# A change to a kernel

A Trainium2 kernel in raw Bass. Each change is traced through the code before it is run; then its result is given, and at the end why.

## The inputs

From the reference program:

~~~python
kernel_name = 'mk_pixart_resid_d4_seqx_r8_5deb8b'
~~~

The reference program's inputs, by name, type and shape:

~~~text
x: float32 [4, 512, 128]
ctx_1024: float32 [4, 77, 128]
condB_tau: float32 [4]
fside_BxS2_0: float32 [4, 77]
condB_pt: float32 [4]
_lenS2: int32 [4]
L0_xcond_Wq: float32 [128, 128]
L0_xcond_bq: float32 [128]
L0_xcond_Wk: float32 [128, 128]
L0_xcond_bk: float32 [128]
L0_xcond_Wv: float32 [128, 128]
L0_xcond_bv: float32 [128]
L0_xcond_Wo: float32 [128, 128]
L0_xcond_bo: float32 [128]
L0_ffn_router_w: float32 [128, 16]
L0_ffn_router_b: float32 [16]
L0_ffn_w1: float32 [16, 128, 256]
L0_ffn_b1: float32 [16, 256]
L0_ffn_w2: float32 [16, 256, 128]
L0_ffn_b2: float32 [16, 128]
L1_xcond_Wq: float32 [128, 128]
L1_xcond_bq: float32 [128]
L1_xcond_Wk: float32 [128, 128]
L1_xcond_bk: float32 [128]
L1_xcond_Wv: float32 [128, 128]
L1_xcond_bv: float32 [128]
L1_xcond_Wo: float32 [128, 128]
L1_xcond_bo: float32 [128]
L1_ffn_Wr: float32 [128, 8]
L1_ffn_br: float32 [8]
L1_ffn_W1: float32 [8, 128, 256]
L1_ffn_b1: float32 [8, 256]
L1_ffn_W2: float32 [8, 256, 128]
L1_ffn_b2: float32 [8, 128]
L2_xcond_W_a: float32 [128, 128]
L2_xcond_W_c: float32 [128, 256]
L2_ffn_in_proj_w: float32 [384, 128]
L2_ffn_in_proj_b: float32 [384]
L2_ffn_out_w: float32 [128, 128]
L2_ffn_out_b: float32 [128]
L2_ffn_ln1_g: float32 [128]
L2_ffn_ln1_b: float32 [128]
L2_ffn_router_w: float32 [8, 128]
L2_ffn_router_b: float32 [8]
L2_ffn_w1: float32 [8, 128, 128]
L2_ffn_b1: float32 [8, 128]
L2_ffn_w2: float32 [8, 128, 128]
L2_ffn_b2: float32 [8, 128]
L2_ffn_ln2_g: float32 [128]
L2_ffn_ln2_b: float32 [128]
L3_xcond_Wq: float32 [128, 128]
L3_xcond_bq: float32 [128]
L3_xcond_Wk: float32 [128, 128]
L3_xcond_bk: float32 [128]
L3_xcond_Wv: float32 [128, 128]
L3_xcond_bv: float32 [128]
L3_xcond_Wo: float32 [128, 128]
L3_xcond_bo: float32 [128]
L3_ffn_gate_w: float32 [16, 128]
L3_ffn_gate_bias: float32 [16]
L3_ffn_w1: float32 [16, 64, 128]
L3_ffn_w2: float32 [16, 128, 64]
L3_ffn_w3: float32 [16, 64, 128]
L3_ffn_ws1: float32 [64, 128]
L3_ffn_ws2: float32 [128, 64]
L3_ffn_ws3: float32 [64, 128]
~~~

## The kernel

This version passes the check below. Parts that the changes do not touch are left out, as marked.

~~~python
from contextlib import ExitStack
import numpy as np
import concourse.bass as bass
from concourse import mybir
from concourse.alu_op_type import AluOpType as ALU
F32 = mybir.dt.float32
BF16 = mybir.dt.bfloat16
U32 = mybir.dt.uint32
I32 = mybir.dt.int32
ACT = mybir.ActivationFunctionType
AX = mybir.AxisListType
P = 128
NB = 4
SQ = 512
TPB = SQ // P
NT = NB * TPB
SK = 77
CK = NB * SK
NH = 16
DK = P // NH
NG = 4
HPG = NH // NG
PAIRS = NH // 2
EPS = 1e-5
# ... lines 25 to 31 stand in the diff
        "front": (1, 0, 2), "R": (3, 3, 3), "CT": (7, 6, 7), "Q": (2, 3, 3), "stats+": (0, 6, 0),
        "norm+": (0, 7, 0), "front+": (0, 0, 1), "stats": (0, 0, 0), "norm": (0, 1, 0)},
    1: {"front": (2, 0, 4), "R": (6, 6, 6), "CT": (14, 12, 14), "M0": (0, 0, 0), "M1": (2, 2, 0),
        "M2": (4, 4, 0), "M3": (6, 6, 0), "MT": (10, 6, 14), "Q": (4, 5, 5), "stats+": (0, 12, 0),
        "norm+": (0, 14, 0), "front+": (0, 0, 2), "stats": (0, 0, 0), "norm": (0, 1, 0)},
    2: {"M0": (0, 0, 0), "M1": (1, 1, 0), "M2": (2, 2, 0), "M3": (3, 3, 0), "MT": (5, 3, 7),
        "front": (1, 0, 2), "R": (3, 3, 3), "CT": (7, 6, 7), "Q": (2, 3, 3), "stats+": (0, 6, 0),
        "norm+": (0, 7, 0), "front+": (0, 0, 1), "stats": (0, 0, 0), "norm": (0, 1, 0)},
    3: {"front": (1, 0, 2), "R": (3, 3, 3), "CT": (7, 6, 7), "LE": (2, 4, 2), "LS0": (3, 4, 5),
        "LN0": (0, 6, 0), "LT0": (7, 0, 7), "LS1": (0, 1, 2), "LN1": (0, 3, 0), "LT1": (4, 0, 5),
        "LS2": (3, 4, 5), "LN2": (0, 6, 0), "LT2": (7, 0, 7), "stats": (0, 0, 0), "norm": (0, 1, 0),
        "LC0": (1, 0, 2), "LO0": (3, 5, 4), "LC1": (6, 0, 6), "LO1": (7, 7, 7)},
    5: {"front": (1, 0, 2), "R": (3, 3, 3), "CT": (7, 6, 7), "M0": (0, 0, 0), "M1": (1, 1, 0),
        "M2": (2, 2, 0), "M3": (3, 3, 0), "MT": (5, 3, 7), "Q": (2, 3, 3), "stats+": (0, 6, 0),
# ... lines 46 to 56 left out
EXPERTS = {1: 16, 3: 8, 5: 8, 7: 16}
HIDDEN_CHUNKS = {1: 2, 3: 2, 5: 1}
GLU_PAIRS = 9
# ... lines 60 to 68 left out
for _name, _n in (("ident", 128), ("head_mask", HPG), ("low_rows", 1), ("high_rows", 1), ("pick_head", NH),
# ... lines 70 to 78 left out
WIDE = ("wide0", "wide1")
SMALL = ("small0", "small1")
# ... lines 81 to 84 left out
class Slots:
    def __init__(self, made, read):
        self.made, self.read = made, read
# ... lines 88 to 97 left out
    def before(self, job):
        slot, n = self.where[job]
        return (self.read[slot], n - 1) if n > 1 else None
    def is_made(self, job):
        slot, n = self.where[job]
        return self.made[slot], n
    def is_read(self, job):
        slot, n = self.where[job]
        return self.read[slot], n
    def bank(self, job):
        return BANK[self.where[job][0]]
def build(nc, A, out):
    with ExitStack() as ctx:
        def sb(name, shape, dt=F32):
            return ctx.enter_context(nc.sbuf_tensor("s_" + name, shape, dt))
        def sem(name):
            return ctx.enter_context(nc.semaphore(name))
        PS = ctx.enter_context(nc.psum_tensor("psum_all", [P, 8, 512], F32))
        X = sb("x_resid", [P, NT, P])
        XN = sb("x_normed", [P, NT, P])
        XT = sb("x_turned", [P, NB, SQ])
# ... lines 119 to 125 left out
        w1 = {1: arena[:, 0:4096].rearrange("p (e h) -> p e h", e=16)}
        w2 = {1: arena[:, 4096:8192].rearrange("p (e c d) -> p e c d", e=16, c=2)}
        w1[3] = sb("w1_3", [P, 8, 256])
        w2[3] = sb("w2_3", [P, 8, 2, P])
        w1[5] = sb("w1_5", [P, 8, P])
        w2[5] = sb("w2_5", [P, 8, 1, P])
        w1[7], w3_7, w2[7] = (arena[:, 1152 * j:1152 * j + 1152].rearrange("p (e c) -> p e c", e=GLU_PAIRS)
                              for j in range(3))
        b2 = {1: sb("b2_1", [16, P]), 3: sb("b2_3", [8, P]), 5: sb("b2_5", [8, P])}
        router = sb("router", [P, 16 + 8 + 8 + 16])
        rw = {1: router[:, 0:16], 3: router[:, 16:24], 5: router[:, 24:32], 7: router[:, 32:48]}
        wloc = sb("wloc", [P, 3, P])
        win5 = sb("win5", [P, 4 * P])
# ... lines 139 to 146 stand in the diff
        rstd = sb("rstd", [P, 2, TPB])
        mhalf = sb("minus_half", [P, TPB])
        KS1 = sb("ks1", [P, NH, CK], BF16)
        KS2 = sb("ks2", [P, NH, CK], BF16)
        att = sb("att", [P, 6, SQ])
        spare = att[:, :, :].rearrange("p a b -> p (a b)")
        kf, kr = spare[:, 0:CK], spare[:, CK:2 * CK]
        kparts = spare[:, 2 * CK:2 * CK + 3 * CK // 2].bitcast(BF16).rearrange("p (j s) -> p j s", j=3)
        KB = spare[:, 1078:1078 + 3 * HPG * CK // 2].bitcast(BF16).rearrange("p (j h s) -> p j h s", j=3, h=HPG)
        keep = spare[:, 0:CK].rearrange("p (b s) -> p b s", b=NB)
        negm = spare[:, CK:2 * CK].rearrange("p (b s) -> p b s", b=NB)
        Eloc = spare[:, 2 * CK:3 * CK]
        Gc = spare[0:SK, 3 * CK:3 * CK + NB * P].rearrange("p (b d) -> p b d", b=NB)
# ... lines 160 to 162 left out
        QS = 3
# ... lines 164 to 167 left out
        T2 = sb("t2", [P, QS, NG, SQ], BF16)
# ... lines 169 to 172 left out
        HS = 3
        hT = sb("hT", [P, HS, 2, SQ])
        Eexp = hT[0:SK, :, :, :]
        gl = hT
        PROD = (arena[:, 6144:8192], hT[:, 0:2, :, :].rearrange("p a b c -> p (a b c)"))
        drow = hT[0:1, 0, :, :].rearrange("p a b -> p (a b)")[:, 0:3 * CK].rearrange("p (j s) -> p j s", j=3)
        dparts = hT[0:1, 1, 0, 0:3 * CK // 2].bitcast(BF16).rearrange("p (j s) -> p j s", j=3)
        LPT = T1[:, 0:2, :, :].rearrange("p a b c -> p (a b c)").bitcast(F32).rearrange("p (b c) -> p b c", b=NB)
        LS = (T2[:, 0:2, :, :].rearrange("p a b c -> p (a b c)").bitcast(F32)[:, 0:NB * TPB * SK]
# ... lines 182 to 199 left out
        ident = consts[:, 0:128]
# ... lines 201 to 226 left out
        s_ones = sem("dve_consts_ready")
        s_delta = sem("delta_parts_ready")
        s_drow = sem("delta_rows_placed")
        s_kb = sem("k_blocks_ready")
        s_ks1 = [sem(f"ks1_placed{a}") for a in range(3)]
        s_ks = [sem(f"ks2_placed{a}") for a in range(3)]
        s_v2 = sem("v2_ready")
        s_q3 = sem("q_parts_ready")
        s_t1 = [sem(f"t1_placed{u}") for u in range(12)]
        s_t2 = [sem(f"t2_placed{u}") for u in range(12)]
        s_nmx = sem("max_ready")
        s_prod = sem("att_out_ready")
        s_lr = sem("logits_ready")
        s_le = sem("logit_exps_ready")
        s_cw = sem("combine_ready")
        s_sil = sem("silu_ready")
        s_glu = sem("glu_hidden_ready")
        s_lg = sem("gauss_arg_ready")
        s_ge = sem("gauss_ready")
        s_gc = sem("gauss_context_ready")
        s_ls = sem("local_scores_ready")
        s_lx = sem("local_exps_ready")
        s_lp = sem("local_probs_ready")
        s_p5 = sem("qk_products_ready")
        s_s5 = sem("mha_shifted_ready")
# ... lines 252 to 258 stand in the diff
        s_dve = [sem(f"dve_chain{i}") for i in range(NL + 1)]
        s_pv = sem("values_summed")
        s_yglu = sem("glu_summed")
        units = [(L, b) for L in range(NL) for b in range(NB)]
        attn_units = [(L, b) for L, b in units if LAYERS[L] == ATTN]
        n_attn = {u: i for i, u in enumerate(attn_units)}
        moe_units = [(L, b) for L, b in units if LAYERS[L] in (MOE, MHA, GLU)]
        n_moe = {u: i for i, u in enumerate(moe_units)}
        exp_units = [u for u in moe_units if LAYERS[u[0]] == MOE]
        n_exp = {u: i for i, u in enumerate(exp_units)}
        def steps_of(L):
            return PAIRS if LAYERS[L] == ATTN else GLU_PAIRS if LAYERS[L] == GLU else EXPERTS[L]
        def following(u):
            L, b = u
            if b < NB - 1:
                return (L, b + 1)
            return (L + 1, 0) if L + 1 < NL and LAYERS[L + 1] not in (LOCAL, MHA) else None
# ... lines 276 to 310 left out
        for L, b in units:
# ... lines 312 to 337 left out
        def _(pe):
            def start(job, kind):
                slots.take(job, kind)
                w = slots.before(job)
                if w:
                    pe.wait_ge(*w)
                return slots.bank(job)
            def finish(job, ins):
                ins.then_inc(slots.is_made(job)[0], 1)
            def have(job):
                pe.wait_ge(*slots.is_read(job))
            def turn(job, src, ready, value):
                pe.wait_ge(ready, value)
                k = start(job, SMALL)
                for i in range(TPB):
                    mm = pe.transpose(PS[:, k, 128 * i:128 * i + 128], src[:, i, :], ident)
                finish(job, mm)
            def front(L, b):
                turn(("T", L, b), XN[:, TPB * b:TPB * b + TPB, :], s_xn, n_in[L, b])
            def keys(a):
# ... lines 358 to 361 left out
                k = start(("K", a), SMALL)
                finish(("K", a), pe.matmul(PS[:, k, 0:CK], wattn[:, a, 1, :], ctxT[:, :], start=True, stop=True))
            def values(a):
                k = start(("V", a), SMALL)
                for b in range(NB):
                    mm = pe.matmul(PS[0:SK, k, 128 * b:128 * b + 128], ctxT[:, SK * b:SK * b + SK],
                                   wattn[:, a, 2, :], start=True, stop=True)
                finish(("V", a), mm)
# ... lines 370 to 372 left out
            def project_q(L, b):
                have(("T", L, b))
                k = start(("Q", L, b), SMALL)
                finish(("Q", L, b), pe.matmul(PS[:, k, :], wattn[:, ATTN_NO[L], 0, :], XT[:, b, :],
                                              start=True, stop=True))
            def max_scores(L, b, i, groups=range(NG)):
# ... lines 379 to 384 left out
                for g in groups:
                    k = start(("M", L, b, i, g), SMALL)
                    o = PS[:, k, 0:HPG * SK].rearrange("p (h s) -> p h s", h=HPG)
                    finish(("M", L, b, i, g),
                           pe.matmul(o, T1[:, u % QS, g, 128 * i:128 * i + 128],
                                     KS1[:, HPG * g:HPG * g + HPG, SK * b:SK * b + SK], start=True, stop=True))
            def turn_max(L, b):
                u = n_attn[L, b]
                pe.wait_ge(s_nmx, u + 1)
                k = start(("MT", L, b), SMALL)
                for i in range(TPB):
                    mm = pe.transpose(PS[0:2 * NH, k, 128 * i:128 * i + 128], nmx2[:, u % 2, i, :], ident)
                finish(("MT", L, b), mm)
            def attn_unit(L, b, hook):
                u = n_attn[L, b]
                def scores(p):
                    k = start(("S", L, b, p), WIDE)
                    for y in range(2):
# ... lines 403 to 406 left out
                        mm = pe.matmul(PS[0:SK, k + y, :], KS2[:, h, keys], T2[:, u % QS, h // HPG, :],
                                       start=False, stop=True)
                    finish(("S", L, b, p), mm)
                have(("MT", L, b))
# ... lines 411 to 416 left out
                for p in range(PAIRS):
                    if p % 2:
# ... lines 419 to 421 left out
                        have(("S", L, b, p - 1))
                        have(("S", L, b, p))
                        for j in range(HPG):
                            mm = pe.matmul(PS[32 * j:32 * j + 32, k, :], V2[:, b, HPG * g + j, :],
                                           Eexp[:, (PAIRS * u + p - 1 + j // 2) % ES, j % 2, :],
                                           start=(g % 2 == 0), stop=(g % 2 == 1))
                        if g % 2:
                            finish(("PV", L, b, g // 2), mm)
                        else:
                            mm.then_inc(s_pv, 1)
# ... lines 432 to 435 left out
            def attn_out(L, b):
                pe.wait_ge(s_prod, n_attn[L, b] + 1)
                k = start(("O", L, b), SMALL)
                for i in range(TPB):
                    mm = pe.matmul(PS[:, k, 128 * i:128 * i + 128], att[:, 5, 128 * i:128 * i + 128],
                                   wattn[:, ATTN_NO[L], 3, :], start=True, stop=True)
                finish(("O", L, b), mm)
            def route(L, b):
                have(("T2" if LAYERS[L] == MHA else "T", L, b))
                if (L, b) == (1, 0):
                    pe.wait_ge(s_w["a"], 16 * 3)
                k = start(("R", L, b), SMALL)
                for i in range(TPB):
                    mm = pe.matmul(PS[:, k, 16 * i:16 * i + EXPERTS[L]], XT[:, b, 128 * i:128 * i + 128], rw[L],
                                   start=True, stop=True)
                finish(("R", L, b), mm)
            def turn_combine(L, b):
                n = n_moe[L, b]
                pe.wait_ge(s_cw, n + 1)
                k = start(("CT", L, b), SMALL)
                for i in range(TPB):
                    if LAYERS[L] == GLU:
                        mm = pe.transpose(PS[0:64, k, 128 * i:128 * i + 128], c7[:, b % 2, i, :], ident)
                    else:
                        mm = pe.transpose(PS[0:EXPERTS[L], k, 128 * i:128 * i + 128],
                                          C[:, TPB * b + i, 0:EXPERTS[L]], ident)
                finish(("CT", L, b), mm)
            def moe_unit(L, b, hook):
                E, NC = EXPERTS[L], HIDDEN_CHUNKS[L]
                pe.wait_ge(s_w[f"m{L}"], 16 * 3)
                def hidden(e):
                    k = start(("H", L, b, e), WIDE)
                    for c in range(NC):
                        mm = pe.matmul(PS[:, k + c, :], w1[L][:, e, 128 * c:128 * c + 128], XT[:, b, :],
                                       start=True, stop=True)
                    finish(("H", L, b, e), mm)
                hidden(0)
                have(("CT", L, b))
                k = start(("B2", L, b), ACC)
                for i in range(TPB):
                    mm = pe.matmul(PS[:, k, 128 * i:128 * i + 128], cT[0:E, b % 2, 128 * i:128 * i + 128],
                                   b2[L][:, :], start=True, stop=True)
                finish(("B2", L, b), mm)
                for e in range(E):
# ... lines 480 to 482 left out
                    have(("H", L, b, e))
                    hs = (E * b + e) % HS
                    for i in range(TPB):
                        for c in range(NC):
                            mm = pe.matmul(PS[:, k, 128 * i:128 * i + 128],
                                           hT[:, hs, c, 128 * i:128 * i + 128],
                                           w2[L][:, e, c, :], start=(c == 0), stop=(c == NC - 1))
                    finish(("Y", L, b, e), mm)
                    hook(e)
            def glu_unit(L, b, hook):
                pe.wait_ge(s_w["m7"], 16 * 3)
                pe.wait_ge(s_pick, 2)
                def hidden(p):
                    k = start(("H", L, b, p), WIDE)
                    pe.matmul(PS[:, k, :], w1[7][:, p, :], XT[:, b, :], start=True, stop=True)
                    finish(("H", L, b, p),
                           pe.matmul(PS[:, k + 1, :], w3_7[:, p, :], XT[:, b, :], start=True, stop=True))
                    have(("CT", L, b))
                    k = start(("CB", L, b, p), SMALL)
                    finish(("CB", L, b, p), pe.matmul(PS[:, k, :], pick7[:, 128 * p:128 * p + 128],
# ... lines 503 to 505 left out
                for p in range(GLU_PAIRS):
# ... lines 507 to 510 left out
                    have(("CB", L, b, p))
                    for i in range(TPB):
                        mm = pe.matmul(PS[:, k, 128 * i:128 * i + 128], gl[:, (GLU_PAIRS * b + p) % 3, 1, 128 * i:128 * i + 128],
                                       w2[7][:, p, :], start=(p == 0 and i == 0), stop=(p == GLU_PAIRS - 1),
                                       skip_group_check=True)
                    if p == GLU_PAIRS - 1:
                        finish(("Y", L, b), mm)
                    else:
                        mm.then_inc(s_yglu, 1)
                    hook(p)
            def turn_context():
                pe.wait_ge(s_w["loc"], 16 * 2)
                pe.wait_ge(s_lg, 1)
                k = start(("E4",), SMALL)
                finish(("E4",), pe.matmul(PS[:, k, 0:CK], wloc[:, 0, :], ctxT[:, :], start=True, stop=True))
            def local_scores(L, b):
                have(("T", L, b))
                have(("E4",))
                k = start(("LS", b), SMALL)
                for i in range(TPB):
                    mm = pe.matmul(PS[:, k, SK * i:SK * i + SK], XT[:, b, 128 * i:128 * i + 128],
                                   Eloc[:, SK * b:SK * b + SK], start=True, stop=True)
                finish(("LS", b), mm)
            def turn_local(L, b):
                pe.wait_ge(s_lp, b + 1)
                k = start(("LT", b), SMALL)
                for i in range(TPB):
                    mm = pe.transpose(PS[0:SK, k, 128 * i:128 * i + 128], LS[:, b, i, :], ident)
                finish(("LT", b), mm)
            def local_context(L, b):
                pe.wait_ge(s_gc, 1)
                have(("LT", b))
                k = start(("LC", b), SMALL)
                finish(("LC", b), pe.matmul(PS[:, k, :], Gc[:, b, :], LPT[0:SK, b, :], start=True, stop=True))
            def local_out(L, b):
                have(("LC", b))
                k = start(("LO", b), SMALL)
                for i in range(TPB):
                    o = PS[:, k, 128 * i:128 * i + 128]
                    pe.matmul(o, local_ctx[:, b, 128 * i:128 * i + 128], wloc[:, 1, :], start=True, stop=False)
                    mm = pe.matmul(o, XT[:, b, 128 * i:128 * i + 128], wloc[:, 2, :], start=False, stop=True)
                finish(("LO", b), mm)
# ... lines 553 to 556 left out
                    front(L + 1, b)
                turn_local(L, NB - 1)
                for b in range(LOCAL_EARLY, NB):
                    local_context(L, b)
                for b in range(LOCAL_EARLY, NB):
                    local_out(L, b)
                for b in range(LOCAL_EARLY, NB):
                    front(L + 1, b)
            def mha_layer(L):
                pe.wait_ge(s_w["m5"], 16 * 3)
                for b in range(NB):
                    have(("T", L, b))
                for i in range(TPB):
                    for b in range(NB):
# ... lines 571 to 583 stand in the diff
                                       hT[:, b % HS, b // HS, 128 * i:128 * i + 128],
                                       win5[:, 3 * P:4 * P], start=True, stop=True)
                    finish(("AO", b), mm)
                    if b == NB - 2:
                        mha_front(L, 0)
                route(L, 0)
                turn_combine(L, 0)
            def mha_front(L, b):
                turn(("T2", L, b), H5[:, TPB * b:TPB * b + TPB, :], s_h5, b + 1)
            def stage_of(stage, L, b):
                if stage in ("stats", "norm"):
                    pass
                elif stage == "keys":
                    pe.wait_ge(s_c, 16 * 2)
# ... lines 598 to 644 left out
        def _(dve):
# ... lines 646 to 648 left out
            def link(ins):
                j = stage[0]
                count[j] += 1
                ins.then_inc(s_dve[j], 1)
                dve.wait_ge(s_dve[j], count[j])
            def made(job):
                dve.wait_ge(*slots.is_made(job))
                return slots.bank(job)
            def read(job, ins):
                ins.then_inc(slots.is_read(job)[0], 1)
# ... lines 659 to 683 left out
            def front_stats(L, b):
                if L == 0:
                    dve.wait_ge(s_x[b], 16)
                norm_stats("in", L, b, tiles(X, b))
            def front_apply(L, b):
                norm_apply("in", L, b, tiles(X, b), tiles(XN, b))
# ... lines 690 to 698 left out
            def keys(a):
                k = made(("K", a))
                read(("K", a), dve.tensor_scalar(kf[:, :], PS[:, k, 0:CK], col(f"bk{a}"), None, ALU.add))
# ... lines 702 to 714 left out
            def values(a):
                k = made(("V", a))
# ... lines 717 to 719 left out
                for half in range(2):
                    for sub in range(2):
                        hs = slice(8 * half + 4 * sub, 8 * half + 4 * sub + 4)
                        c0 = 16 * half + 8 * sub
                        for b in range(NB):
                            ins = dve.tensor_tensor(V2[:, b, hs, c0:c0 + DK], v[:, b, hs, :], bias[:, hs, :], ALU.add)
                read(("V", a), ins)
# ... lines 727 to 742 left out
            def max_scores(L, b, i):
# ... lines 744 to 746 left out
                for g in range(NG):
                    job = ("M", L, b, i, g)
                    k = made(job)
                    read(job, dve.tensor_reduce(nmx[:, u % 2, i, HPG * g:HPG * g + HPG],
                                                PS[:, k, 0:HPG * SK].rearrange("p (h s) -> p h s", h=HPG),
                                                AX.X, ALU.max, negate=True))
# ... lines 753 to 760 left out
            def join_heads(L, b):
# ... lines 762 to 765 left out
                k = made(jb)
                dve.scalar_tensor_tensor(att[:, 2, :], PS[:, k, :], low, att[:, 0, :], ALU.mult, ALU.add)
                read(jb, dve.scalar_tensor_tensor(att[:, 3, :], PS[:, k, :], high, att[:, 1, :], ALU.mult, ALU.add))
# ... lines 769 to 774 left out
            def add_out(L, b):
                k = made(("O", L, b))
                dve.wait_ge(s_bo, n_attn[L, b] + 1)
                x = tiles(X, b)
                read(("O", L, b), dve.tensor_tensor(x, PS[:, k, :].rearrange("p (i d) -> p i d", i=TPB), x, ALU.add))
# ... lines 780 to 792 left out
            def chosen(dst, K, n):
                io = const("iota16")[:, 0:n]
                for i in range(TPB):
                    ins = dve.tensor_tensor(oh[:, i, 0:K, 0:n], over(io, K), spread(if8[:, i, 0:K], n), ALU.is_equal)
                link(ins)
                for i in range(TPB):
                    ins = dve.tensor_reduce(dst[:, i, :], oh[:, i, 0:K, 0:n].rearrange("p k e -> p e k"), AX.X, ALU.add)
                link(ins)
            def logits_of(L, b):
                k = made(("R", L, b))
                E = EXPERTS[L]
                z = PS[:, k, 0:16 * TPB].rearrange("p (i e) -> p i e", i=TPB)[:, :, 0:E]
                read(("R", L, b), dve.tensor_tensor(lg[:, :, 0:E], z, over(row(f"rb{L}"), TPB), ALU.add))
                settled(("R", L, b))
                return lg[:, :, 0:E]
            def route_moe(L, b):
                E = EXPERTS[L]
# ... lines 810 to 825 left out
                link(dve.tensor_reduce(r1[:, 0, :], em if L == 1 else ex, AX.X, ALU.add))
# ... lines 827 to 829 left out
            def route_mha(L, b):
                E = EXPERTS[L]
# ... lines 832 to 839 left out
            def route_glu(L, b):
# ... lines 841 to 844 left out
                link(dve.tensor_tensor(s, sig, over(row("rb7"), TPB), ALU.add))
                link(dve.tensor_reduce(g8[:, :, 0:4], s.rearrange("p i (g e) -> p i g e", g=4), AX.X, ALU.max))
# ... lines 847 to 853 left out
                for i in range(TPB):
                    ins = dve.tensor_tensor(sm[:, i, :].rearrange("p (g e) -> p g e", g=4),
                                            s[:, i, :].rearrange("p (g e) -> p g e", g=4), spread(kg[:, i, :], 4), ALU.mult)
                link(ins)
                for i in range(TPB):
                    v = sm[:, i, :].rearrange("p (g e) -> p g e", g=4)
                    ins = dve.tensor_tensor(v, v, spread(kb[:, i, :], 4), ALU.add)
# ... lines 861 to 876 left out
            def moe_unit(L, b, hook):
                dst = H5 if L == 5 else X
                E = EXPERTS[L]
                k = made(("B2", L, b))
                d = tiles(dst, b)
                read(("B2", L, b), dve.tensor_tensor(d, PS[:, k, :].rearrange("p (i d) -> p i d", i=TPB), d, ALU.add))
                last = ("B2", L, b)
                for e in range(E):
                    k = made(("Y", L, b, e))
                    settled(last)
                    for i in range(TPB):
                        t = TPB * b + i
                        ins = dve.scalar_tensor_tensor(dst[:, t, :], PS[:, k, 128 * i:128 * i + 128],
                                                       C[:, t, e:e + 1], dst[:, t, :], ALU.mult, ALU.add)
                    last = ("Y", L, b, e)
                    read(last, ins)
                    hook(e)
                settled(last)
                if L == 5:
# ... lines 896 to 900 left out
                    link(dve.tensor_tensor(y, y, s, ALU.add))
                    link(dve.tensor_tensor(tiles(X, b), tiles(X, b), y, ALU.add))
            def glu_unit(L, b, hook):
                for p in range(GLU_PAIRS):
# ... lines 905 to 907 left out
                    k = made(("H", L, b, p))
                    read(("H", L, b, p), dve.tensor_tensor(gl[:, x, 0, :], PS[:, k + 1, :], gl[:, x, 0, :], ALU.mult))
                    settled(("H", L, b, p))
                    k = made(("CB", L, b, p))
                    if n >= 3:
                        glu_summed(dve, n - 3)
                    read(("CB", L, b, p), dve.tensor_tensor(gl[:, x, 1, :], PS[:, k, :], gl[:, x, 0, :], ALU.mult))
                    hook(p)
                k = made(("Y", L, b))
                x = tiles(X, b)
                read(("Y", L, b), dve.tensor_tensor(x, PS[:, k, :].rearrange("p (i d) -> p i d", i=TPB), x, ALU.add))
            def window_prep():
# ... lines 920 to 925 left out
                link(dve.tensor_scalar(lrow[:, 3, :], pt, WINDOW, None, ALU.add))
# ... lines 927 to 931 left out
                for b in range(NB):
                    ins = dve.scalar_tensor_tensor(keep[:, b, :], io, en[:, b:b + 1], negm[:, b, :], ALU.is_le, ALU.mult)
# ... lines 934 to 942 left out
            def local_scores(L, b):
                k = made(("LS", b))
                s = LS[:, b, :, :]
                read(("LS", b), dve.tensor_tensor(s, PS[:, k, 0:TPB * SK].rearrange("p (i s) -> p i s", i=TPB),
                                                  over(keep[:, b, :], TPB), ALU.mult))
                settled(("LS", b))
                link(dve.tensor_tensor(s, s, over(negm[:, b, :], TPB), ALU.add))
                link(dve.tensor_reduce(r1[:, 0, :], s, AX.X, ALU.max))
                dve.tensor_tensor(s, s, spread(r1[:, 0, :], SK), ALU.subtract).then_inc(s_ls, 1)
            def local_probs(L, b):
                s = LS[:, b, :, :]
                dve.wait_ge(s_lx, b + 1)
                link(dve.tensor_reduce(r1[:, 1, :], s, AX.X, ALU.add))
                link(dve.reciprocal(r1[:, 2, :], r1[:, 1, :]))
                dve.tensor_tensor(s, s, spread(r1[:, 2, :], SK), ALU.mult).then_inc(s_lp, 1)
            def local_add(L, b):
                dve.wait_ge(*slots.is_read(("LO", b)))
                x = tiles(X, b)
                link(dve.tensor_tensor(x, tiles(XN, b), x, ALU.add))
# ... lines 962 to 967 left out
                    front(L + 1, b)
                local_probs(L, NB - 1)
                for b in range(LOCAL_EARLY, NB):
                    local_add(L, b)
                    front_stats(L + 1, b)
                    if b > LOCAL_EARLY:
                        front_apply(L + 1, b - 1)
                front_apply(L + 1, NB - 1)
            def mha_layer(L):
                def project(i):
                    for b in range(NB):
                        k = made(("QKV", b, i))
                        read(("QKV", b, i), dve.tensor_tensor(QKV[:, b, i, :], PS[:, k, 0:3 * P], row("in_b"), ALU.add))
# ... lines 981 to 987 stand in the diff
                                  for x in range(3))
                    return sc4, mx, sm, rs
                def scores(j):
                    sc4, mx, _, _ = parts(j)
                    dve.wait_ge(s_p5, j + 1)
                    link(dve.tensor_reduce(m5[:, j % 2, 0, :], PROD[j % 2].rearrange("p (x d) -> p x d", d=DK), AX.X, ALU.add))
                    link(dve.tensor_reduce(mx, sc4.rearrange("p t s h -> p t h s"), AX.X, ALU.max))
                    for t in range(NB):
                        ins = dve.tensor_tensor(sc4[:, t, :, :], sc4[:, t, :, :], over(mx[:, t, :], NB), ALU.subtract)
                    ins.then_inc(s_s5, 1)
                def probs(j):
                    sc4, _, sm, rs = parts(j)
                    dve.wait_ge(s_e5, j + 1)
                    link(dve.tensor_reduce(sm, sc4.rearrange("p t s h -> p t h s"), AX.X, ALU.add))
                    link(dve.reciprocal(rs, sm))
                    for t in range(NB):
                        ins = dve.tensor_tensor(sc4[:, t, :, :], sc4[:, t, :, :], over(rs[:, t, :], NB), ALU.mult)
                    ins.then_inc(s_pr5, 1)
# ... lines 1006 to 1023 stand in the diff
                project(2)
                project(3)
                for j in range(TPB):
                    probs(j)
                    if j + 1 < TPB:
                        scores(j + 1)
                    weighted_values(j)
                def finish_h(b):
                    h = tiles(H5, b)
                    norm_apply("ln1", L, b, h, h)
                    link(dve.tensor_tensor(h, h, over(row("ln1_g"), TPB), ALU.mult))
                    dve.tensor_tensor(h, h, over(row("ln1_b"), TPB), ALU.add).then_inc(s_h5, 1)
                    dve.wait_ge(s_h5, b + 1)
                for b in range(NB):
                    k = made(("AO", b))
                    dve.wait_ge(s_ob, b + 1)
                    h = tiles(H5, b)
                    read(("AO", b), dve.tensor_tensor(h, PS[:, k, :].rearrange("p (i d) -> p i d", i=TPB), tiles(XN, b), ALU.add))
# ... lines 1042 to 1092 left out
            for n, (L, b) in enumerate(units):
# ... lines 1094 to 1110 left out
                        if at == step:
                            stage_of(*x)
                    if prev and step == EPILOGUE[L][0]:
                        divide_heads(*prev)
                    if step == 3 and (L, b) == (1, 2):
                        k_prep(1)
                    if step == 1 and (L, b) == (3, 1):
                        k_prep(2)
                    if step == 1 and (L, b) == (3, 2):
                        window_prep()
                if LAYERS[L] == ATTN:
                    for p in range(PAIRS):
                        hook(p)
                else:
                    {MOE: moe_unit, MHA: moe_unit, GLU: glu_unit}[LAYERS[L]](L, b, hook)
        @block.scalar
        def _(act):
            chain = [0]
            def made(job):
                act.wait_ge(*slots.is_made(job))
                return slots.bank(job)
            def read(job, ins):
                ins.then_inc(slots.is_read(job)[0], 1)
            def move(job, dst, src):
                k = made(job)
                read(job, nc.scalar.copy(dst, src(k)))
            def front(L, b):
                move(("T", L, b), XT[:, b, :], lambda k: PS[:, k, :])
            def make_q(L, b):
                u = n_attn[L, b]
                k = made(("Q", L, b))
                act.wait_ge(s_tau, 1)
                if u:
                    act.wait_ge(s_q3, u)
                    act.wait_ge(s_t1[u - 1], 16 * 12)
# ... lines 1146 to 1148 left out
                read(("Q", L, b), nc.scalar.activation(qparts[:, 0, :], PS[:, k, :], ACT.Identity, bias=bias, scale=scale))
            def place_max(L, b):
                u = n_attn[L, b]
                move(("MT", L, b), T2[96:128, u % QS, :, :],
                     lambda k: PS[0:2 * NH, k, :].unsqueeze(1).to_broadcast([2 * NH, NG, SQ]))
            def attn_unit(L, b, hook):
                u = n_attn[L, b]
                for p in range(PAIRS):
                    k = made(("S", L, b, p))
                    if PAIRS * u + p >= ES:
                        values_summed(act, PAIRS * u + p - ES)
                    read(("S", L, b, p), nc.scalar.activation(Eexp[:, (PAIRS * u + p) % ES, :, :], PS[0:SK, k:k + 2, :], ACT.Exp))
                    hook(p)
            def part_heads(L, b):
                u = n_attn[L, b]
                k = made(("PV", L, b, 0))
# ... lines 1165 to 1167 left out
                read(("PV", L, b, 0), nc.scalar.mul(att[:, 1, :], PS[:, k, :], const("low_rows")))
            def route(L, b):
                E = EXPERTS[L]
                if LAYERS[L] == GLU:
                    act.wait_ge(s_cw, n_moe[L, b])
                    k = made(("R", L, b))
                    read(("R", L, b), nc.scalar.activation(r16[:, 0, :, :], PS[:, k, 0:16 * TPB].rearrange("p (i e) -> p i e", i=TPB),
# ... lines 1175 to 1178 left out
            def turn_combine(L, b):
                if LAYERS[L] == GLU:
                    move(("CT", L, b), cT7[:, b % 2, :], lambda k: PS[0:64, k, :])
                else:
                    move(("CT", L, b), cT[0:EXPERTS[L], b % 2, :], lambda k: PS[0:EXPERTS[L], k, :])
            def moe_unit(L, b, hook):
                E, NC = EXPERTS[L], HIDDEN_CHUNKS[L]
                for e in range(E):
                    k = made(("H", L, b, e))
                    n = E * b + e
                    if n >= HS:
                        act.wait_ge(*slots.is_made(("Y", L, (n - HS) // E, (n - HS) % E)))
                    for c in range(NC):
                        ins = nc.scalar.activation(hT[:, n % HS, c, :], PS[:, k + c, :], ACT.Relu if L == 3 else ACT.Gelu,
                                                   bias=col(f"b1_{L}", NC * e + c))
                    read(("H", L, b, e), ins)
                    hook(e)
            def glu_unit(L, b, hook):
                for p in range(GLU_PAIRS):
                    n = GLU_PAIRS * b + p
                    k = made(("H", L, b, p))
# ... lines 1200 to 1204 left out
            def gauss():
                act.wait_ge(s_lg, 1)
                nc.scalar.activation(gau[:, 2, :], gau[:, 1, :], ACT.Exp, scale=-1.0 / DEV_POW).then_inc(s_ge, 1)
                move(("E4",), Eloc, lambda k: PS[:, k, 0:CK])
# ... lines 1209 to 1211 left out
            def turn_local(L, b):
                move(("LT", b), LPT[0:SK, b, :], lambda k: PS[0:SK, k, :])
            def local_context(L, b):
                move(("LC", b), local_ctx[:, b, :], lambda k: PS[:, k, :])
            def local_out(L, b):
                k = made(("LO", b))
                read(("LO", b), nc.scalar.activation(XN[:, TPB * b:TPB * b + TPB, :],
# ... lines 1219 to 1221 left out
                local_exps(L, NB - 1)
                for b in range(LOCAL_EARLY):
                    front(L + 1, b)
                turn_local(L, NB - 1)
                for b in range(LOCAL_EARLY, NB):
                    local_context(L, b)
                for b in range(LOCAL_EARLY, NB):
                    local_out(L, b)
                for b in range(LOCAL_EARLY, NB):
                    front(L + 1, b)
            def mha_layer(L):
                for j in range(TPB):
                    act.wait_ge(s_s5, j + 1)
# ... lines 1235 to 1241 stand in the diff
            def stage_of(stage, L, b):
                if stage == "front":
                    move(("T2" if LAYERS[L] == MHA else "T", L, b), XT[:, b, :], lambda k: PS[:, k, :])
                elif stage[0] == "L":
                    {"E": lambda L, b: gauss(), "S": local_exps, "N": lambda L, b: None, "T": turn_local,
                     "C": local_context, "O": local_out}[stage[1]](L, b)
                elif stage == "Q":
                    make_q(L, b)
                elif stage == "MT":
                    place_max(L, b)
                elif stage == "R":
                    route(L, b)
                elif stage == "CT":
                    turn_combine(L, b)
            act.wait_ge(s_c, 16 * 2)
            nc.scalar.copy(KS2[96:128, :, :], const("pick_head")[96:128, :].unsqueeze(2).to_broadcast([32, NH, CK])).then_inc(s_pick, 1)
            for x in BEFORE:
                stage_of(*x)
                if x[0] == "Q":
                    u = x[2]
                    act.wait_ge(*slots.is_read(x))
                    for g in range(NG):
                        nc.scalar.copy(T1[0:32, u, g, :], qparts[32 * g:32 * g + 32, 0, :]).then_inc(s_t1[u], 16)
                    act.wait_ge(s_q3, u + 1)
                    nc.scalar.copy(T1[32:64, u, 0, :], qparts[0:32, 1, :]).then_inc(s_t1[u], 16)
            act.wait_ge(s_rows, 16 * 4)
            nc.scalar.copy(pick7[:, :], H5[0:64, 0:GLU_PAIRS, :].rearrange("p a b -> p (a b)")).then_inc(s_pick, 1)
# ... lines 1269 to 1288 left out
                {ATTN: attn_unit, MOE: moe_unit, MHA: moe_unit, GLU: glu_unit}[LAYERS[L]](L, b, hook)
        @block.gpsimd
        def _(pool):
            pool.memset(mhalf[:, :], -0.5).then_inc(s_pool0, 1)
            pool.memset(V2[:, :, :, :], 0.0).then_inc(s_pool0, 1)
            pool.wait_ge(s_pool0, 2)
            for half in range(2):
                for sub in range(2):
                    h0, c0 = 8 * half + 4 * sub, 16 - 16 * half + 8 * sub
                    for b in range(NB):
                        ins = pool.memset(V2[:, b, h0:h0 + 4, c0:c0 + DK], 1.0)
            ins.then_inc(s_pool0, 1)
            pool.memset(T1[96:128, :, :, :], 1.0).then_inc(s_pool0, 1)
            pool.wait_ge(s_pool0, 4)
# ... lines 1303 to 1311 stand in the diff
                        ins = pool.tensor_tensor(pv[:, t, s, :].rearrange("p (h d) -> p h d", h=NH),
                                                 prob.unsqueeze(2).to_broadcast([P, NH, DK]),
                                                 QKV[:, s, j, 2 * P:3 * P].rearrange("p (h d) -> p h d", h=NH), ALU.mult)
                ins.then_inc(s_pv5, 1)
            for n, (which, L, b) in enumerate(norms):
                if (which, L, b) == ("ln1", 5, 0):
                    for j in range(TPB):
                        pool.wait_ge(s_pin, j + 1)
                        if j >= 2:
                            pool.wait_ge(s_s5, j - 1)
                        prod = PROD[j % 2].rearrange("p (t s c) -> p t s c", t=NB, s=NB)
                        for t in range(NB):
                            ins = pool.tensor_tensor(prod[:, t, :, :],
                                                     QKV[:, t, j, 0:P].unsqueeze(1).to_broadcast([P, NB, P]),
                                                     QKV[:, :, j, P:2 * P], ALU.mult)
                        ins.then_inc(s_p5, 1)
                        if j == 1:
                            for t in range(NB):
                                x = XN[:, TPB * t:TPB * t + TPB, :]
                                pool.tensor_tensor(x, x, row("out_b").unsqueeze(1).to_broadcast([P, TPB, P]),
                                                   ALU.add).then_inc(s_ob, 1)
# ... lines 1333 to 1336 left out
                pool.tensor_scalar(vare[:, n % 2, :], mv[:, n % 2, :, 1], EPS, None, ALU.add).then_inc(s_vare, 1)
                pool.wait_ge(s_vare, n + 1)
                pool.tensor_tensor(rstd[:, n % 2, :], vare[:, n % 2, :], mhalf[:, :], ALU.pow).then_inc(s_rstd, 1)
                if which == "in" and LAYERS[L] == ATTN:
                    pool.wait_ge(s_xn, n_in[L, b])
                    x = X[:, TPB * b:TPB * b + TPB, :]
                    bo = row(f"bo{ATTN_NO[L]}").unsqueeze(1).to_broadcast([P, TPB, P])
                    pool.tensor_tensor(x, x, bo, ALU.add).then_inc(s_bo, 1)
        @block.sync
        def _(sp):
            xd = A["x"].rearrange("(t p) d -> p t d", p=P)
            sp.dma_start(drow[:, 0, :], A["delta"]).then_inc(s_dl, 16)
            sp.dma_start(ctxT[:, :], A["ctxT"]).then_inc(s_kw, 16)
            sp.dma_start(wattn[:, 0, :, :], A["wattn"][:, 0]).then_inc(s_kw, 16)
            sp.dma_start(consts[:, :], A["consts"]).then_inc(s_c, 16)
            sp.dma_start(cols[:, :], A["cols"]).then_inc(s_c, 16)
            sp.dma_start(X[:, 0:TPB, :], xd[:, 0:TPB, :]).then_inc(s_x[0], 16)
            sp.dma_start(rows[:, :], A["rows"].partition_broadcast(P)).then_inc(s_rows, 16)
            sp.dma_start(ctxN[:, :, :], A["ctxN"]).then_inc(s_rows, 16)
            sp.dma_start(leni[:, :], A["lens"].partition_broadcast(P)).then_inc(s_rows, 16)
            sp.dma_start(H5[0:64, 0:GLU_PAIRS, :], A["pick_pair"]).then_inc(s_rows, 16)
            for b in range(1, NB):
                sp.dma_start(X[:, TPB * b:TPB * b + TPB, :], xd[:, TPB * b:TPB * b + TPB, :]).then_inc(s_x[b], 16)
            def place(dst, src, done):
                for g in range(NG):
                    sp.dma_start(dst(g), src(g)).then_inc(done, 16)
# ... lines 1363 to 1370 left out
            def place_k(a):
                sp.wait_ge(s_kb, a + 1)
                place_keys(KS1, (0, 0, 0), s_ks1[a])
                place_keys(KS2, (1, 1, 2), s_ks[a])
            def place_q(u):
                sp.wait_ge(s_q3, u + 1)
                place_queries(u, T1, (0, 1, 2), s_t1[u])
                place_queries(u, T2, (0, 1, 0), s_t2[u])
            sp.wait_ge(s_ones, 1)
            sp.wait_ge(s_delta, 1)
            for j in range(3):
                sp.dma_start(KS1[96 + j:97 + j, :, :], dparts[:, j, :].unsqueeze(1).to_broadcast([1, NH, CK])).then_inc(s_drow, 16)
            place_k(0)
            for u in range(2):
                sp.wait_ge(s_q3, u + 1)
                place_queries(u, T2, (0, 1, 0), s_t2[u])
            sp.dma_start(router[:, :], A["router"]).then_inc(s_w["a"], 16)
            for a in (1, 2):
                sp.dma_start(wattn[:, a, :, :], A["wattn"][:, a]).then_inc(s_w["a"], 16)
            def load_experts(L):
                sp.dma_start(w1[L][:, :, :] if L > 1 else w1[L], A[f"w1_{L}"]).then_inc(s_w[f"m{L}"], 16)
                sp.dma_start(w2[L][:, :, :, :] if L > 1 else w2[L], A[f"w2_{L}"]).then_inc(s_w[f"m{L}"], 16)
                sp.dma_start(b2[L][:, :], A[f"b2_{L}"]).then_inc(s_w[f"m{L}"], 16)
            place_q(2)
            load_experts(1)
            place_q(3)
            load_experts(3)
            load_experts(5)
            sp.dma_start(wloc[:, :, :], A["wloc"]).then_inc(s_w["loc"], 16)
            sp.dma_start(win5[:, :], A["win5"]).then_inc(s_w["loc"], 16)
            place_k(1)
            for u in range(4, 8):
# ... lines 1403 to 1408 stand in the diff
            for u in range(8, 12):
                place_q(u)
            od = out.rearrange("(t p) d -> p t d", p=P)
            for b in range(NB):
                sp.wait_ge(*slots.is_read(("Y", 7, b)))
                sp.dma_start(od[:, TPB * b:TPB * b + TPB, :], X[:, TPB * b:TPB * b + TPB, :]).then_inc(s_out, 16)
            sp.wait_ge(s_out, 16 * NB)
def constants():
    r = np.arange(P)
    c = np.zeros((P, CONSTS_N), np.float32)
    def put(name, v):
        a, b = CONSTS[name]
        c[:, a:b] = v
    put("ident", np.eye(P))
# ... lines 1423 to 1436 left out
def lay_out(i):
# ... lines 1438 to 1449 left out
    for L in (0, 1, 3):
# ... lines 1451 to 1455 left out
    for L, n, k1, k2, kb in ((1, 0, "w1", "w2", "b2"), (3, 1, "W1", "W2", "b2")):
# ... lines 1457 to 1492 left out
~~~

## The check

Each version is built for the chip and then run in the instruction-level simulator with its race detector on. The run must end, and the outputs must be finite and agree with the reference within bounds. A version can fail by a data race, a semaphore race, a deadlock, NaN or inf, wrong values, a read of memory that it has not written, or a refusal by the build. The simulator fills memory that was never written with NaN and refuses most reads of bytes that still belong to an earlier tile. The race detector takes semaphore waits and drains, with what follows from them, as order. Queue order serves between TensorE's matmuls and transposes, except in the row-tile case below; on another engine it does not order a compute instruction's write after an earlier compute instruction's read, whatever the distance. It also counts as data races, when nothing orders them, two engines on one PSUM bank and 32-partition quadrant, reads included; two matmuls from different row tiles of one tiling mode into one bank and quadrant; and two Pool instructions in which different Q7 cores both read or both write the same 16 partitions, the cores being counted from each operand's start partition. A wait on an engine's compute instruction covers its earlier compute instructions. Most reads of SBUF or PSUM bytes last written under another tensor's name are refused, padding included.

## Change 1, to the kernel above

~~~diff
--- before.py
+++ after.py
@@ -25,7 +25,7 @@
 ATT_SCALE = float(np.float32(1.0) / np.sqrt(np.float32(DK)))
 BIG = 1e30
 LOCAL_EARLY = 2
-POOL_FROM = 2
+POOL_FROM = 1
 WINDOW, DEV_POW, MASKED = 16.0, 128.0, 1e9
 PLACES = {
     0: {"M0": (0, 0, 0), "M1": (1, 1, 0), "M2": (2, 2, 0), "M3": (3, 3, 0), "MT": (5, 3, 7),
@@ -139,8 +139,8 @@
         QKV = arena[:, 0:6144].rearrange("p (t s c) -> p t s c", t=NB, s=TPB)
         H5 = sb("h5", [P, NT, P])
         local_ctx = H5[:, :, :].rearrange("p t d -> p (t d)").rearrange("p (b s) -> p b s", b=NB)
-        PV5 = w1[3][:, :, :].rearrange("p e c -> p (e c)")
-        LCTX = w2[3][:, :, :, :].rearrange("p e c d -> p (e c d)").rearrange("p (t j d) -> p t j d", t=NB, j=TPB)
+        PV5 = [w.rearrange("p (t s c) -> p t s c", t=NB, s=NB) for w in
+               (w1[3][:, :, :].rearrange("p e c -> p (e c)"), w2[3][:, :, :, :].rearrange("p e c d -> p (e c d)"))]
         stats = sb("stats", [P, TPB, 6])
         mv = sb("mv", [P, 2, TPB, 2])
         vare = sb("vare", [P, 2, TPB])
@@ -252,7 +252,8 @@
         s_e5 = sem("mha_exps_ready")
         s_pr5 = sem("mha_probs_ready")
         s_pv5 = sem("mha_pool_values_ready")
-        s_c5 = sem("mha_ctx_ready")
+        s_c5 = sem("mha_values_ready")
+        s_av5 = sem("mha_values_summed")
         s_h5 = sem("h_ready")
         s_pin = sem("qkv_ready")
         s_actc = sem("act_chain")
@@ -571,13 +572,20 @@
                         k = start(("QKV", b, i), SMALL)
                         finish(("QKV", b, i), pe.matmul(PS[:, k, 0:3 * P], XT[:, b, 128 * i:128 * i + 128],
                                                         win5[:, 0:3 * P], start=True, stop=True))
-                pe.wait_ge(s_c5, TPB)
+                ks = [start(("AT", c), WIDE) for c in range(2)]
+                for j in range(TPB):
+                    pe.wait_ge(s_c5, j + 1)
+                    pe.wait_ge(s_pv5, j + 1)
+                    for t in range(NB):
+                        for s in range(NB):
+                            mm = pe.matmul(PS[:, ks[t // 2] + t % 2, 128 * j:128 * j + 128], PV5[j % 2][:, t, s, :], ident,
+                                           start=(s == 0), stop=(s == NB - 1))
+                        if j == TPB - 1 and t % 2:
+                            finish(("AT", t // 2), mm)
+                    if j < TPB - 1:
+                        mm.then_inc(s_av5, 1)
                 for b in range(NB):
-                    k = start(("AT", b), SMALL)
-                    for i in range(TPB):
-                        mm = pe.transpose(PS[:, k, 128 * i:128 * i + 128], LCTX[:, b, i, :], ident)
-                    finish(("AT", b), mm)
-                    have(("AT", b))
+                    have(("AT", b // 2))
                     k = start(("AO", b), SMALL)
                     for i in range(TPB):
                         mm = pe.matmul(PS[:, k, 128 * i:128 * i + 128],
@@ -981,7 +989,6 @@
                     settled(("QKV", NB - 2, i))
                     settled(("QKV", NB - 1, i))
                     dve.engine_nop().then_inc(s_pin, 1)
-                pv = PV5.rearrange("p (t s c) -> p t s c", t=NB, s=NB)
                 def parts(j):
                     sc4 = m5[:, j % 2, 0, :].rearrange("p (t s h) -> p t s h", t=NB, s=NB)
                     mx, sm, rs = (m5[:, j % 2, 1, 64 * x:64 * x + 64].rearrange("p (t h) -> p t h", t=NB)
@@ -1006,18 +1013,15 @@
                     dve.wait_ge(s_pr5, j + 1)
                 def weighted_values(j):
                     sc4, _, _, _ = parts(j)
+                    pv = PV5[j % 2]
+                    if j >= 2:
+                        dve.wait_ge(s_av5, j - 1)
                     for t in range(POOL_FROM):
                         for s in range(NB):
                             ins = dve.tensor_tensor(pv[:, t, s, :].rearrange("p (h d) -> p h d", h=NH),
                                                     spread(sc4[:, t, s, :], DK),
                                                     QKV[:, s, j, 2 * P:3 * P].rearrange("p (h d) -> p h d", h=NH), ALU.mult)
-                    link(ins)
-                    for t in range(NB):
-                        if t == POOL_FROM:
-                            dve.wait_ge(s_pv5, j + 1)
-                        ins = dve.tensor_reduce(LCTX[:, t, j, :], pv[:, t, :, :].rearrange("p s c -> p c s"), AX.X, ALU.add)
                     ins.then_inc(s_c5, 1)
-                    dve.wait_ge(s_c5, j + 1)
                 project(0)
                 project(1)
                 scores(0)
@@ -1235,7 +1239,10 @@
                     sc = m5[:, j % 2, 0, :]
                     nc.scalar.activation(sc, sc, ACT.Exp, scale=ATT_SCALE).then_inc(s_e5, 1)
                 for b in range(NB):
-                    move(("AT", b), hT[:, b % HS, b // HS, :], lambda k: PS[:, k, :])
+                    k = made(("AT", b // 2))
+                    ins = nc.scalar.copy(hT[:, b % HS, b // HS, :], PS[:, k + b % 2, :])
+                    if b % 2:
+                        read(("AT", b // 2), ins)
                     if b == NB - 2:
                         move(("T2", L, 0), XT[:, 0, :], lambda k: PS[:, k, :])
                 turn_combine(L, 0)
@@ -1303,9 +1310,9 @@
             pool.wait_ge(s_rows, 16 * 4)
             def weighted_values(j):
                 pool.wait_ge(s_pr5, j + 1)
-                if j:
-                    pool.wait_ge(s_c5, j)
-                pv = PV5.rearrange("p (t s c) -> p t s c", t=NB, s=NB)
+                if j >= 2:
+                    pool.wait_ge(s_av5, j - 1)
+                pv = PV5[j % 2]
                 for t in range(POOL_FROM, NB):
                     for s in range(NB):
                         prob = m5[:, j % 2, 0, 16 * (NB * t + s):16 * (NB * t + s) + 16]
@@ -1403,6 +1410,7 @@
                 place_q(u)
             place_k(2)
             sp.wait_ge(s_c5, TPB)
+            sp.wait_ge(s_pv5, TPB)
             sp.dma_start(w1[7], A["w1_7"]).then_inc(s_w["m7"], 16)
             sp.dma_start(w3_7, A["w3_7"]).then_inc(s_w["m7"], 16)
             sp.dma_start(w2[7], A["w2_7"]).then_inc(s_w["m7"], 16)
~~~

### Trace

1. Hunks in diff order.
 - `POOL_FROM` goes from 2 to 1, so DVE makes products for t=0 and Pool for t=1..3.
 - `PV5` becomes two buffers, views of `w1[3]` and `w2[3]`; `LCTX` disappears.
 - Semaphore `s_av5` is added, and `s_c5` is renamed in text only.
 - PE: `("AT", c)` takes two WIDE slots (four banks). Identity matmuls sum over s and transpose, and `have(("AT", b // 2))` replaces the per-b wait.
 - DVE: the old `pv` goes. `weighted_values` loses its reduce, its `link`, the `s_pv5` wait and the trailing `s_c5` wait, and gains an `s_av5` wait.
 - ACT: the per-b `move` becomes a copy whose `read` increment is sent only for odd b.
 - Pool: waits on `s_av5` for j >= 2 instead of on `s_c5`.
 - SP: one more wait, on `s_pv5`, before the layer 7 weights.

2. Shapes. `w1[3]` holds 8*256 = 2048 floats per partition, and `w2[3]` holds 8*2*128 = 2048. NB*NB*128 = 2048, so both views fit exactly. For the matmul, the stationary `PV5[j%2][:, t, s, :]` is [128 tokens, 128 channels] and the moving operand is `ident`. The product is the transpose, [channels, tokens], as AO needs for its stationary operand `hT`. Both operands are fp32 in SBUF and the output is 128 fp32 columns in one bank, all legal.

3. Do the accumulation groups clear one another? Bank t receives column block j with `start=(s == 0)`. The Trainium skill's PSUM page says the first matmul of a group clears the written-bits of the whole bank in its quadrants but not the data. Block j=0 is complete after s=3, before block j=1 starts in that bank, so its sums stay. The groups run one after another in each bank, which closes this.

4. PE increments. For j=0,1,2 the last `mm` (t=3, s=3) increments `s_av5`, to 1, 2, 3. At j=3, t=1 finishes `("AT", 0)` and t=3 finishes `("AT", 1)`; the `s_av5` branch is skipped. Each slot's made count rises once.

5. Buffer reuse. j=0 writes `PV5[0]`, j=1 writes `PV5[1]`. At j=2 DVE and Pool wait `s_av5` >= 1, so PE has read j=0; at j=3 they wait for 2, so PE has read j=1. PE reads j only after `s_c5` >= j+1 and `s_pv5` >= j+1. DVE and Pool write disjoint t. This is ordered.

6. Does the loss of DVE's trailing wait let `scores(j + 2)` overwrite `m5[:, j % 2]` under DVE's own read in `weighted_values(j)`? Between them stands `probs(j + 1)`, whose `link` makes DVE wait for an instruction issued after those reads, and that wait covers earlier ones. For DVE's own reads it is closed.

7. The same question for Pool's read of `m5`: DVE no longer waits `s_pv5`. `scores(2)` waits `s_p5` >= 3, set by Pool's third product pass. That covers Pool's `weighted_values(0)` only if Pool issues it earlier. The call stands in lines 1333 to 1336, which are left out, so this stays open and carries no weight.

8. SP's load of `w1[7]` overwrites `QKV` in the arena. It waits `s_c5` = 4 and `s_pv5` = 4, covering both engines' last reads.

9. WIDE slots. `ks` takes both before the j loop, and `start` waits for the preceding readers, the `("H", ...)` jobs of layer 3 on ACT, which are behind in ACT's program. The later `hidden(0)` of layer 5 waits for the AT reads. Nothing here blocks by itself.

10. The j loop's progress. DVE runs `probs(0)`, `scores(1)`, `weighted_values(0)`, then the same for 1; neither of these first two trips waits on `s_av5`. PE has finished all its QKV projections before the loop, since DVE's `project(3)` comes before it. On the printed DVE and PE lines, `s_av5` = 1 follows once Pool delivers its j=0 products.

11. ACT's tail against PE's tail, by hand. ACT b=0: waits AT 0 made, copies bank k. b=1: copies bank k+1 and increments the read of AT 0. PE b=0 and b=1: `have(("AT", 0))` passes, then AO 0 and AO 1 follow.

12. Trip b=2, ACT: `made(("AT", 1))` passes and `nc.scalar.copy(hT[:, 2, 0, :], ...)` runs. `if b % 2:` is false, so no read increment is sent. Then `if b == NB - 2:` is true, and `move(("T2", L, 0), ...)` makes ACT wait for T2 to be made.

13. Trip b=2, PE: `have(("AT", b // 2))` is `have(("AT", 1))`, a wait on the n-th read of that slot. The only line that sends it is ACT's `read(("AT", b // 2), ins)` at b=3. T2 is made by `mha_front(L, 0)`, which PE issues at `if b == NB - 2`, after this `have` and after AO 2.

14. Could another engine make T2 or release the slot? `turn(("T2", L, b), ...)` with its `finish` is PE code only, and the AT copies are on ACT only. The slot's read count cannot reach n by an older job, since n counts this use. So ACT at b=2 waits for PE's T2, and PE at b=2 waits for ACT's b=3. In the version before, each b had its own AT job read by its own `move`, so PE's b=2 wait was met before ACT reached T2.

15. The cycle is formed from printed lines and holds on every schedule. The `m5` ordering of step 7 is only possible and rests on unseen lines. The forecast is a hang in the multi-head layer, with PE, ACT and then DVE (waiting for `("AO", 2)`) stopped.

Verdict before the run: it deadlocks (chance of passing: 3 in 100).

### Result

The version deadlocked.

~~~text
DeadlockException: Deadlock detected!
simulate(): machine quiescent with 25 timeline(s) still parked — deadlock:
  core 0 I-2828: parked on SemWait { wait: SyncWait { sync_type: semaphore, id: 107, ant_name: Some("read_wide1"), wait_mode: sem_ge_imm, wait_value: Some(81), wait_reg: None }, receive_overhead_ns: 12 }
  core 0 I-6403: parked on SemWait { wait: SyncWait { sync_type: semaphore, id: 103, ant_name: Some("made_small1"), wait_mode: sem_ge_imm, wait_value: Some(117), wait_reg: None }, receive_overhead_ns: 11 }
  core 0 I-8586: parked on SemWait { wait: SyncWait { sync_type: semaphore, id: 102, ant_name: Some("made_small0"), wait_mode: sem_ge_imm, wait_value: Some(118), wait_reg: None }, receive_overhead_ns: 8 }
  core 0 I-9212: parked on SemWait { wait: SyncWait { sync_type: semaphore, id: 130, ant_name: Some("mean_var_ready"), wait_mode: sem_ge_imm, wait_value: Some(27), wait_reg: None }, receive_overhead_ns: 35 }
[cut]
~~~

## Trying a fix

Steps 12 to 14 found this: `read_wide1` at 81 fits PE's `have(("AT", 1))`, whose increment ACT sends only at b=3. The two `made_small` waits are likely ACT's for T2 and DVE's for AO 2; `mean_var_ready` is likely Pool's. The message is cut. ACT must copy b=3 before waiting for T2.

~~~diff
--- before.py
+++ after.py
@@ -1244,5 +1244,5 @@
                     if b % 2:
                         read(("AT", b // 2), ins)
-                    if b == NB - 2:
+                    if b == NB - 1:
                         move(("T2", L, 0), XT[:, 0, :], lambda k: PS[:, k, :])
                 turn_combine(L, 0)
~~~

At b=3 ACT needs only `("AT", 1)`, already made, so it releases the slot before it waits for T2. PE then passes its b=2 wait, makes AO 2 and reaches `mha_front`. No count changes, and `turn_combine` still follows T2 on ACT. The risk that remains is step 7: `scores(2)` may overwrite `m5` before Pool has read it, if the left-out lines place Pool's `weighted_values(0)` after its third product pass. Chance of passing: 82 in 100.

The patched version passed the check.

The pass confirms the step 12 to 14 cycle and that no second fault in this check lay behind it; the patched version was not run on a chip. The patch cures the fault and keeps the whole change, with one guard moved. It gives up the T2 copy running before ACT's b=3 copy. The `made_small` and `mean_var_ready` readings stay likely, resting partly on left-out slot and Pool lines.

## Why change 1 failed

A wait is safe only if the increment it needs does not itself stand behind that wait. The rule comes from the code's own waits; engines synchronise only through semaphores, by the Trainium skill's overview. Before the change each b had its own AT job, released by its own `move`. ACT therefore released the job of b=2 before it waited for T2, and PE needed the release for b=3 only after it had issued T2. The waits stand in the instruction streams, so a chip would be expected to hang too (not run).

The trace in hindsight. The forecast was right, and by the true cause: steps 12 to 14 decided it, and they hold.

Step 7 rested on left-out lines. Its doubt was Pool's reads of `m5` with DVE's `s_pv5` wait gone. The patched version has that wait gone too and still passed, so the checker saw no race there; on a chip it was not tried.

To carry over. When several iterations come to share one job's release, recheck every wait placed between the shared copies on the releasing engine: whatever it waits for must not be issued by the other engine after its wait for that release.
